# A change to a kernel

A Trainium2 kernel in raw Bass. Each change is traced through the code before it is run; then its result is given, and at the end why.

## The inputs

From the reference program:

~~~python
kernel_name = 'mk_flamingo_gated_d4_seqx_r8_3ce2c0'
~~~

The reference program's inputs, by name, type and shape:

~~~text
x: float32 [16, 128, 256]
fside_S2_0: float32 [128]
ctx_2048: float32 [16, 128, 256]
mask_BxS2_ik0: int32 [16, 128]
mask_BxSxS2_ff0: float32 [16, 128, 128]
g_xattn: float32 [4]
g_ffn: float32 [4]
L0_xattn_k: float32 [16, 256]
L0_ffn_gate_w: float32 [256, 32]
L0_ffn_w_gate: float32 [32, 256, 96]
L0_ffn_w_up: float32 [32, 256, 96]
L0_ffn_w_down: float32 [32, 96, 256]
L1_xattn_Wq: float32 [256, 256]
L1_xattn_bq: float32 [256]
L1_xattn_Wk: float32 [256, 256]
L1_xattn_bk: float32 [256]
L1_xattn_Wv: float32 [256, 256]
L1_xattn_bv: float32 [256]
L1_xattn_Wo: float32 [256, 256]
L1_xattn_bo: float32 [256]
L1_xattn_ln_gamma: float32 [256]
L1_xattn_ln_beta: float32 [256]
L1_xattn_residual_scale: float32 []
L1_ffn_W_gate: float32 [16, 256]
L1_ffn_W_qkv: float32 [768, 256]
L2_xattn_wq: float32 [256, 2048]
L2_xattn_wk: float32 [256, 512]
L2_xattn_wv: float32 [256, 512]
L2_xattn_wo: float32 [2048, 256]
L2_xattn_wk_ctx: float32 [256, 512]
L2_xattn_wv_ctx: float32 [256, 512]
L2_xattn_q_norm_w: float32 [128]
L2_xattn_k_norm_w: float32 [128]
L2_ffn_gate_w: float32 [1024, 256]
L2_ffn_gate_b: float32 [1024]
L2_ffn_val_w: float32 [1024, 256]
L2_ffn_val_b: float32 [1024]
L2_ffn_out_w: float32 [256, 1024]
L2_ffn_out_b: float32 [256]
L3_xattn_wq: float32 [256, 256]
L3_xattn_bq: float32 [256]
L3_xattn_wk: float32 [256, 256]
L3_xattn_bk: float32 [256]
L3_xattn_wv: float32 [256, 256]
L3_xattn_bv: float32 [256]
L3_xattn_wo: float32 [256, 256]
L3_xattn_bo: float32 [256]
L3_ffn_w12: float32 [8, 256, 256]
L3_ffn_w3: float32 [8, 256, 128]
L3_ffn_router_w: float32 [8, 256]
L3_ffn_expert_bias: float32 [8]
L3_ffn_sw1: float32 [1024, 256]
L3_ffn_sw2: float32 [1024, 256]
L3_ffn_sw3: float32 [256, 1024]
~~~

## The kernel

This version passes the check below. Parts that the changes do not touch are left out, as marked.

~~~python
from contextlib import ExitStack
import concourse.bass as bass
import numpy as np
from concourse import mybir
ALU = mybir.AluOpType
ACT = mybir.ActivationFunctionType
AX = mybir.AxisListType
F32 = mybir.dt.float32
BF16 = mybir.dt.bfloat16
I32 = mybir.dt.int32
U16 = mybir.dt.uint16
B, P, C = 16, 128, 256
# ... lines 13 to 187 left out
def phase_setup(nc, D, G):
    with Phase(nc, "setup") as ph:
# ... lines 190 to 195 left out
        def _(sp):
            def load(dst, src):
                n[0] += 16
                sp.dma_start(dst, src).then_inc(loaded, 16)
            load(g_raw[:, 0:4], D["g_xattn"].partition_broadcast(P))
            load(g_raw[:, 4:8], D["g_ffn"].partition_broadcast(P))
            load(G["ident"][:], D["c_ident"])
            load(G["identb"][:].bitcast(U16), D["c_identb"])
            load(G["minus_half"][:], D["c_minus_half"])
            load(G["eps"][:], D["c_eps"])
# ... lines 206 to 214 left out
def phase_hyena(nc, D, G):
    HG, HI = 16, 8
    with Phase(nc, "hyena") as ph:
# ... lines 218 to 222 left out
        with Phase(nc, "hyA") as pa:
# ... lines 224 to 310 left out
            def _(act):
                for b in range(B):
                    act.wait_ge(xT_ps, b + 1)
                    for dst, at in ((vT, 0), (ctxT, C)):
                        act.activation(dst[:, :, b * P:(b + 1) * P],
                                       pT[b % 2][:, at:at + C].rearrange("p (k t) -> p k t", k=KC),
                                       ACT.Copy).then_inc(evac, 1)
        with Phase(nc, "hyB") as pb:
# ... lines 319 to 335 left out
            def _(sp):
                G["load"](sp, "gate")
                G["load"](sp, "moe")
                G["load"](sp, "zero")
# ... lines 340 to 444 left out
class LaneSums:
    ROWS = 48
    COLS = 1024
    def __init__(self, ph, D, G):
        self.D, self.G = D, G
        self.part = [ph.sb(f"lanes{i}", [self.ROWS, 1 + self.COLS]) for i in range(2)]
        self.part_in = [ph.sem(f"lanes_in{i}") for i in range(2)]
        self.summed = ph.sem("lanes_summed")
    def load(self, sp, n):
        if n >= 2:
            sp.wait_ge(self.summed, n)
        sp.dma_start(self.part[n % 2][:, 1:1 + self.COLS], self.D["l2f_lanes"][:, n * self.COLS:(n + 1) * self.COLS]
                     ).then_inc(self.part_in[n % 2], 16)
# ... lines 458 to 515 left out
def phase_gating0(nc, D, G):
    NE, TOPK, SB = L0["NE"], L0["TOPK"], L0["SB"]
    CAP = 2 * (B * P * TOPK // NE)
    FLOOR = -3.0e38
    with Phase(nc, "gate0") as ph:
# ... lines 521 to 535 left out
        def turned(b):
# ... lines 537 to 549 left out
        def _(pe):
# ... lines 551 to 557 left out
            def scores(b):
# ... lines 559 to 561 left out
                for k in range(KC):
                    last = pe.matmul(logit(b), lhsT=turned(b)[:, k, :], rhs=G["l0_gate_w"][:, k, :],
# ... lines 564 to 582 left out
        def _(act):
            for b in range(B):
# ... lines 585 to 587 left out
                act.activation(turned(b), pT[b % 2][:, 0:C].rearrange("p (k t) -> p k t", k=KC),
# ... lines 589 to 615 left out
                                     ALU.subtract))
            dve.wait_ge(masks, 1)
            dve.wait_ge(ranks, 1)
            ch(dve.tensor_scalar(need[:], pC[:, 0:NE], 1.0 / P, 63.5 / P, ALU.mult, ALU.add))
            ch(dve.tensor_scalar(need[:], need[:], ROUND, -ROUND, ALU.add, ALU.add))
            ch(dve.tensor_tensor(prod[:], need[:].unsqueeze(1).to_broadcast([P, NE, NE]),
                                 below[:].rearrange("p (e f) -> p e f", e=NE), ALU.mult))
            ch(dve.tensor_reduce(offs[:], prod[:], AX.X, ALU.add))
            R = pR[:].rearrange("p (b e) -> p b e", e=NE)
            ch(dve.scalar_tensor_tensor(slot[:], R[:, 0:SB, :], 1.0, offs[:].unsqueeze(1).to_broadcast([P, SB, NE]),
                                        ALU.add, ALU.add))
            ch(dve.tensor_tensor(slot[:], slot[:], chosen[:, 0:SB, :], ALU.mult))
            ch(dve.scalar_tensor_tensor(until[:], need[:], float(P), offs[:], ALU.mult, ALU.add))
            dve.wait_ge(exp_done, 1)
            ch(dve.tensor_tensor(probs[:], probs[:], chosen[:], ALU.mult))
            ch(dve.tensor_reduce(red[:], probs[:], AX.X, ALU.add))
            ch(dve.reciprocal(rec[:], red[:]))
            ch(dve.tensor_tensor(probs[:], probs[:], bc(rec[:], NE), ALU.mult))
            dve.scalar_tensor_tensor(G["w_all"][:], R, float(CAP), probs[:], ALU.is_lt, ALU.mult)
L0 = {"NE": 32, "TOPK": 8, "SB": 9, "EARLY": 4, "HID": 96}
L0["NT"] = (L0["SB"] * P * L0["TOPK"] + L0["NE"] * (P - 1)) // P
def phase_l0_ffn(nc, D, G):
    NE, TOPK, SB, NT, HID = L0["NE"], L0["TOPK"], L0["SB"], L0["NT"], L0["HID"]
    CH, NC, KT, EC = 384, 8, 3, 4
    XR, YR, GR = 6, 3, 2
    early, late = range(SB, SB + L0["EARLY"]), range(SB + L0["EARLY"], B)
    items = ([("dense", b, c) for b in early for c in range(NC)] + [("routed", j, 0) for j in range(NT)]
             + [("dense", b, c) for b in late for c in range(NC)])
    Q, R0 = len(items), len(early) * NC
    R1 = R0 + NT
    turns = []
    for q in range(Q + 1):
        if R0 <= q + 2 < R1:
            turns.append(("routed", q + 2 - R0))
        if 0 < q:
            turns.append(("hidden", q - 1))
    at = {t: i for i, t in enumerate(turns)}
    outs = {}
    for kind, i, c in items:
        outs.setdefault((kind, i), len(outs))
    lastq = {(kind, i): q for q, (kind, i, c) in enumerate(items)}
    dense_q = [q for q, item in enumerate(items) if item[0] == "dense"]
    lane_at = {dense_q[3 * n + 2]: n for n in range(B)}
    combine_at = {R1 + 4 + 5 * b // 2: b for b in range(SB)}
    assert len(combine_at) == SB and max(combine_at) <= Q + 4
    weight_at = {2 + 2 * b: b for b in range(SB)}
    W = G["W"]
    with Phase(nc, "moe") as ph:
        pG, pU, pT, pO = ([ph.ps(f"{n}{i}") for i in range(2)] for n in ("pG", "pU", "pT", "pO"))
        act_g, hid, hidw = ([ph.sb(f"{n}{i}", [P, CH]) for i in range(2)] for n in ("act_g", "hid", "hidw"))
        hT = [ph.sb(f"hT{i}", [P, KT, P]) for i in range(2)]
        xg = [ph.sb(f"xg{i}", [P, C]) for i in range(XR)]
        xgT = [ph.sb(f"xgT{i}", [P, KC, P]) for i in range(2)]
        y = [ph.sb(f"y{i}", [P, C]) for i in range(YR)]
        yk_all = ph.sb("yk", [P, GR, TOPK * C])
        yk = [yk_all[:, i, :].rearrange("p (k c) -> p k c", k=TOPK) for i in range(GR)]
        slots, slot_i = ph.sb("slots", [P, SB, TOPK]), ph.sb("slot_i", [P, SB, TOPK], I32)
        weight, match = ph.sb("weight", [P, SB, TOPK]), ph.sb("match", [P, TOPK, NE])
        starts = ph.sb("starts", [1, NT])
        passed = yk_all[0:1, :, :].rearrange("p g c -> p (g c)")[:, 0:NT * NE].rearrange("p (j e) -> p j e", e=NE)
        owner, owner_i = ph.sb("owner", [1, NT]), ph.sb("owner_i", [1, NT], I32)
        dx, dy, slot, w_all, xnT = G["route_x"], G["route_y"], G["slot"], G["w_all"], G["xnT"]
        (const_in, steps, slotted, owners, turned, turn_read, gu_ps, silu_done, gated, ready, down_done, out_read,
         scattered, combined) = (
            ph.sem(n) for n in ("const_in", "steps", "slotted", "owners", "turned", "turn_read", "gu_ps", "silu_done",
                                "gated", "ready", "down_done", "out_read", "scattered", "combined"))
        xg_in, y_out = [ph.sem(f"xg_in{i}") for i in range(XR)], [ph.sem(f"y_out{i}") for i in range(YR)]
        yk_in = [ph.sem(f"yk_in{i}") for i in range(GR)]
        lanes = LaneSums(ph, D, G)
        block = ph.block()
        @block.sync
        def _(sp):
            def load(j):
                sp.dma_start(xg[j % XR][:], dx[j * P:(j + 1) * P, :]).then_inc(xg_in[j % XR], 16)
            sp.dma_start(starts[:], D["c_starts0"].unsqueeze(0)).then_inc(const_in, 16)
            lanes_early = len(early) * NC // 3
            lanes.load(sp, 0)
            lanes.load(sp, 1)
            for n in range(2, lanes_early + 1):
                lanes.load(sp, n)
# ... lines 696 to 708 stand in the diff
        @block.gpsimd
        def _(pool):
            pool.wait_ge(*G["zeroed"])
            pool.wait_ge(slotted, 1)
            for b in range(SB):
                for k in range(TOPK):
                    pool.wait_ge(gu_ps, 1 + 5 * (TOPK * b + k) // 12)
                    pool.indirect_dma_start(dx, bass.IndirectOffsetOnAxis(slot_i[:, b, k:k + 1], 0), G["xn_kept"][b][:],
                                            None).then_inc(scattered, 16)
            for r in range(YR):
                pool.wait_ge(y_out[r], 16 * len(range(r, NT, YR)))
            for b in range(SB):
                if b >= GR:
                    pool.wait_ge(combined, b - GR + 1)
                for k in range(TOPK):
                    pool.indirect_dma_start(yk[b % GR][:, k, :], None, dy,
                                            bass.IndirectOffsetOnAxis(slot_i[:, b, k:k + 1], 0)
                                            ).then_inc(yk_in[b % GR], 16)
        @block.tensor
        def _(pe):
            pe.wait_ge(*G["loaded"]["moe"])
            expert = {}
            def place(t):
                if t >= 2:
                    pe.wait_ge(turn_read, t - 1)
                return pT[t % 2]
            def turn_routed(j):
                bank = place(at["routed", j])
                pe.wait_ge(xg_in[j % XR], 16 * (j // XR + 1))
                for k in range(KC):
                    last = pe.transpose(bank[:, k * P:(k + 1) * P], xg[j % XR][:, k * P:(k + 1) * P], G["ident"][:])
                last.then_inc(turned, 1)
            def turn_hidden(q):
                bank = place(at["hidden", q])
                pe.wait_ge(ready, q + 1)
                if items[q][0] == "routed":
                    last = pe.transpose(bank[0:HID, 0:P], hidw[q % 2][:, 0:HID], G["ident"][:])
                else:
                    for k in range(KT):
                        last = pe.transpose(bank[:, k * P:(k + 1) * P], hidw[q % 2][:, k * P:(k + 1) * P],
                                            G["ident"][:])
                last.then_inc(turned, 1)
            def up(q):
                kind, i, c = items[q]
                if q >= 2:
                    pe.wait_ge(ready, q - 1)
                if kind == "dense":
                    for j, ps in enumerate((pG, pU)):
                        for k in range(KC):
                            w = W["e_gu"][:, k, :].rearrange("p (e t i) -> p e t i", t=2, i=HID)
                            last = pe.matmul(ps[q % 2][:, 0:CH].rearrange("p (e i) -> p e i", i=HID),
                                             lhsT=xnT[:, k, (i - SB) * P:(i - SB + 1) * P],
                                             rhs=w[:, c * EC:(c + 1) * EC, j, :], start=(k == 0), stop=(k == KC - 1))
                else:
                    if i == 0:
                        pe.wait_ge(owners, 1)
                        expert[0] = pe.value_load(owner_i[0:1, 0:1], min_val=0, max_val=NE - 1)
                    pe.wait_ge(turn_read, at["routed", i] + 1)
                    for k in range(KC):
                        last = pe.matmul(pG[q % 2][:, 0:2 * HID], lhsT=xgT[i % 2][:, k, :],
                                         rhs=W["e_gu"][:, k, bass.ds(expert[i] * 2 * HID, 2 * HID)], start=(k == 0),
                                         stop=(k == KC - 1))
                last.then_inc(gu_ps, 1)
                if kind == "routed" and i + 1 < NT:
                    expert[i + 1] = pe.value_load(owner_i[0:1, i + 1:i + 2], min_val=0, max_val=NE - 1)
            def down(q):
                kind, i, c = items[q]
                o = outs[kind, i]
                pe.wait_ge(turn_read, at["hidden", q] + 1)
                if c == 0 and o >= 2:
                    pe.wait_ge(out_read, o - 1)
                if kind == "dense":
                    for k in range(KT):
                        last = pe.matmul(pO[o % 2][:, 0:C], lhsT=hT[q % 2][:, k, :], rhs=W["e_down"][:, c * KT + k, :],
                                         start=(c == 0 and k == 0), stop=(c == NC - 1 and k == KT - 1))
                else:
                    w = W["e_downx"].rearrange("p k c -> p (k c)")[:, bass.ds(expert[i] * C, C)]
                    last = pe.matmul(pO[o % 2][:, 0:C], lhsT=hT[q % 2][0:HID, 0, :], rhs=w, start=True, stop=True)
                last.then_inc(down_done, 1)
            for q in range(Q + 2):
                if q < Q:
                    up(q)
# ... lines 791 to 797 left out
        def _(act):
            def evict_routed(j):
                t = at["routed", j]
                act.wait_ge(turned, t + 1)
# ... lines 802 to 805 left out
            def evict_hidden(q):
                t = at["hidden", q]
                act.wait_ge(turned, t + 1)
                if q >= 2:
                    act.wait_ge(down_done, q - 1)
                if items[q][0] == "routed":
# ... lines 812 to 815 left out
            def silu(q):
                n = HID if items[q][0] == "routed" else CH
# ... lines 818 to 829 left out
        def _(dve):
# ... lines 831 to 838 left out
            def own():
                dve.wait_ge(const_in, 16)
                ch(dve.tensor_tensor(passed, bc(starts[:], NE),
                                     G["until"][0:1, :].unsqueeze(1).to_broadcast([1, NT, NE]), ALU.is_ge))
                ch(dve.tensor_reduce(owner[:], passed, AX.X, ALU.add))
                dve.tensor_scalar(owner_i[:], owner[:], float(NE - 1), None, ALU.min).then_inc(owners, 1)
            def multiply(q):
                kind, i, c = items[q]
                dve.wait_ge(silu_done, q + 1)
                if q >= 2:
                    dve.wait_ge(turned, at["hidden", q - 2] + 1)
                if kind == "routed":
# ... lines 851 to 859 left out
            def finish(q):
# ... lines 861 to 865 left out
                if kind == "routed":
# ... lines 867 to 872 left out
            def combine(b):
# ... lines 874 to 877 left out
                dve.sem_inc(combined, 1)
            lanes.start(dve)
# ... lines 880 to 883 left out
            for q in range(Q + 5):
# ... lines 885 to 894 left out
                if q in lane_at:
                    lanes.vector(dve, lane_at[q], lane_at[q] % 2)
                if q in combine_at:
                    combine(combine_at[q])
            lanes.finish(dve)
# ... lines 900 to 945 left out
def phase_l1_attention(nc, D, G):
    W = G["W"]
    with Phase(nc, "l1x") as ph:
# ... lines 949 to 979 left out
        def _(sp):
            sp.dma_start(mask_i[:], D["mask_T"]).then_inc(mask_in, 16)
            G["load"](sp, "l2")
            G["load"](sp, "l2f")
# ... lines 984 to 1577 left out
def phase_l2_attention(nc, D, G):
    W, x_all = G["W"], G["x_all"]
    D4 = 4 * P
    with Phase(nc, "l2x") as ph:
# ... lines 1582 to 1604 left out
        names = ("const_in", "tables", "cT_ready", "proj_ps", "sq_done", "mul_done", "rms_steps", "add_done",
                 "krows_ready", "turned", "turn_read", "v_ps", "v_read", "sc_ps", "max_steps", "nb_ready", "exp_done",
# ... lines 1607 to 1640 left out
        def _(pe):
# ... lines 1642 to 1653 left out
            def trans(b, p, u):
# ... lines 1655 to 1664 left out
                last.then_inc(S["turned"], 1)
# ... lines 1666 to 1758 left out
        def _(act):
# ... lines 1760 to 1766 left out
            def evacuate(b, p, u):
                act.wait_ge(S["turned"], 6 * b + u + 1)
# ... lines 1769 to 1869 left out
        def _(dve):
# ... lines 1871 to 1891 left out
            def key_norm(b, p, u):
# ... lines 1893 to 1899 left out
                after(dve, S["turned"], 6 * b + (u if u else -4))
# ... lines 1901 to 1967 left out
def phase_l2_ffn(nc, D, G):
    W, gam = G["W"], G["w_mean"]
    HID = 1024
    HT = HID // P
    with Phase(nc, "l2f") as ph:
# ... lines 1973 to 1995 left out
        def _(sp):
            for n in ("gate_b", "val_b", "out_b"):
                sp.dma_start(rows[n][:], D[f"L2_{n}"].partition_broadcast(P)).then_inc(const_in, 16)
            G["load"](sp, "l3f")
# ... lines 2000 to 2096 left out
def phase_l3_ffn(nc, D, G, out):
    NE, TOPK, CH, NC = 8, 2, 256, 4
    NT = (B * P * TOPK + NE * (P - 1)) // P
    EARLY, PACE0 = 10, 10
    FLOOR, XR, YR, GR = -3.0e38, 8, 3, 4
    items = ([("shared", b, c) for b in range(EARLY) for c in range(NC)] + [("routed", j, 0) for j in range(NT)]
             + [("shared", b, c) for b in range(EARLY, B) for c in range(NC)])
    Q, R0 = len(items), EARLY * NC
    R1 = R0 + NT
# ... lines 2106 to 2108 left out
    for q in range(Q + 1):
        if R0 <= q + 2 < R1:
            turns.append(("routed", q + 2 - R0))
# ... lines 2112 to 2114 left out
    at = {t: i for i, t in enumerate(turns)}
# ... lines 2116 to 2119 left out
    with Phase(nc, "l3f") as ph:
# ... lines 2121 to 2125 left out
        below, starts = ph.sb("below", [P, NE * NE]), ph.sb("starts", [P, NT])
# ... lines 2127 to 2134 left out
        passed, owner, owner_i = ph.sb("passed", [1, NT, NE]), ph.sb("owner", [1, NT]), ph.sb("owner_i", [1, NT], I32)
        act_g, hid = ([ph.sb(f"{n}{i}", [P, CH]) for i in range(2)] for n in ("act_g", "hid"))
        hT = [ph.sb(f"hT{i}", [P, KC, P]) for i in range(2)]
        xg = [ph.sb(f"xg{i}", [P, C]) for i in range(XR)]
# ... lines 2139 to 2143 left out
        (const_in, logits, exp_done, steps, chosen, ranked, owners, slotted, turned, turn_read, gu_ps,
         silu_done, hid_done, down_done, out_read, scattered, combined, stored) = (
            ph.sem(n) for n in ("const_in", "logits", "exp_done", "steps", "chosen", "ranked", "owners",
                                "slotted", "turned", "turn_read", "gu_ps", "silu_done", "hid_done", "down_done",
                                "out_read", "scattered", "combined", "stored"))
        xg_in, y_out = [ph.sem(f"xg_in{i}") for i in range(XR)], [ph.sem(f"y_out{i}") for i in range(YR)]
# ... lines 2150 to 2157 left out
        def _(sp):
            def load(j):
                sp.dma_start(xg[j % XR][:], dx[j * P:(j + 1) * P, :]).then_inc(xg_in[j % XR], 16)
# ... lines 2161 to 2167 left out
            for j in range(XR):
                load(j)
            for j in range(NT):
                sp.wait_ge(out_read, outs["routed", j] + 1)
                sp.dma_start(dy[j * P:(j + 1) * P, :], y[j % YR][:]).then_inc(y_out[j % YR], 16)
                if j + XR < NT:
                    sp.wait_ge(turned, at["routed", j] + 1)
                    load(j + XR)
            for b in range(B):
                sp.wait_ge(combined, b + 1)
# ... lines 2178 to 2180 left out
        def _(pool):
# ... lines 2182 to 2189 left out
            for r in range(YR):
                pool.wait_ge(y_out[r], 16 * len(range(r, NT, YR)))
            for b in range(B):
                if b >= GR:
                    pool.wait_ge(combined, b - GR + 1)
# ... lines 2195 to 2200 left out
        def _(pe):
# ... lines 2202 to 2207 left out
            def turn_x(b):
                bank = place(at["x", b])
# ... lines 2210 to 2212 left out
                last.then_inc(turned, 1)
            def turn_routed(j):
                bank = place(at["routed", j])
                pe.wait_ge(xg_in[j % XR], 16 * (j // XR + 1))
                for k in range(KC):
                    last = pe.transpose(bank[:, k * P:(k + 1) * P], xg[j % XR][:, k * P:(k + 1) * P], G["ident"][:])
                last.then_inc(turned, 1)
            def turn_hidden(q):
                bank = place(at["hidden", q])
# ... lines 2222 to 2225 left out
                last.then_inc(turned, 1)
            def up(q):
                kind, i, c = items[q]
                xT, n = sources(q)
                if kind == "shared":
                    cols = slice(2 * CH * c, 2 * CH * (c + 1))
                    pe.wait_ge(turn_read, at["x", i] + 1)
                else:
# ... lines 2234 to 2237 left out
                    pe.wait_ge(turn_read, at["routed", i] + 1)
# ... lines 2239 to 2244 left out
            def down(q):
                kind, i, c = items[q]
                o, n = outs[kind, i], sources(q)[1] // P
                pe.wait_ge(turn_read, at["hidden", q] + 1)
# ... lines 2249 to 2258 left out
            def scores(b):
                pe.wait_ge(turn_read, at["x", b] + 1)
# ... lines 2261 to 2295 left out
        def _(act):
            def evict_x(b):
                t = at["x", b]
                act.wait_ge(turned, t + 1)
                act.activation(xnT[:, :, b * P:(b + 1) * P], pT[t % 2][:, 0:C].rearrange("p (k t) -> p k t", k=KC),
                               ACT.Copy).then_inc(turn_read, 1)
            def evict_routed(j):
                t = at["routed", j]
                act.wait_ge(turned, t + 1)
# ... lines 2305 to 2308 left out
            def evict_hidden(q):
                t, n = at["hidden", q], sources(q)[1]
                act.wait_ge(turned, t + 1)
# ... lines 2312 to 2337 left out
        def _(dve):
# ... lines 2339 to 2376 left out
            def route_owners():
                ch(dve.scalar_tensor_tensor(until[:], need[:], float(P), offs[:], ALU.mult, ALU.add))
                ch(dve.tensor_tensor(passed[:], bc(starts[0:1, :], NE), until[0:1, :].unsqueeze(1).to_broadcast([1, NT, NE]),
# ... lines 2380 to 2392 left out
            def gated(q):
                _, n = sources(q)
                dve.wait_ge(silu_done, q + 1)
                if q >= 2:
                    dve.wait_ge(turned, at["hidden", q - 2] + 1)
                dve.tensor_tensor(hid[q % 2][:, 0:n], act_g[q % 2][:, 0:n], pA[q % 3][:, n:2 * n],
                                  ALU.mult).then_inc(hid_done, 1)
            def finish(q):
# ... lines 2401 to 2405 left out
                if kind == "routed":
# ... lines 2407 to 2414 left out
            def combine(b):
# ... lines 2416 to 2421 left out
                dve.sem_inc(combined, 1)
# ... lines 2423 to 2452 left out
def program(nc, D, out):
    with ExitStack() as top:
# ... lines 2455 to 2470 left out
        def cut(t, at, k, n):
            return t[:, at:at + k * n].rearrange("p (k n) -> p k n", k=k)
# ... lines 2473 to 2475 left out
        rows = P * L0["NT"]
        G["route_x"], G["route_y"] = (nc.dram_tensor(n, (rows, C), F32).ap() for n in ("route_x", "route_y"))
        G["zeroed"] = (sems["zero"], 16)
        at = 0
        for name, k, n in BIG_L2:
            W[name] = cut(big, at, k, n)
            at += k * n
        G["l2f_all"] = big[:, at - 3 * Ternary.COLS:at]
# ... lines 2484 to 2486 left out
        at = 0
        for name, k, n in BIG_L3:
            W[name] = cut(big, at, k, n)
            at += k * n
        at = 0
        for name, k, n in SMALL:
            W[name] = cut(small, at, k, n)
            at += k * n
        G["l0_gate_w"] = W["L0_ffn_gate_w"]
        G["W"] = W
        def load(sp, what):
            if what == "moe":
                for n in ("e_gu", "e_down", "e_downx"):
                    sp.dma_start(W[n], D[n]).then_inc(sems["moe"], 16)
            if what in ("l2", "l2f", "l3f"):
                for n in {"l2": BIG_L2[:6], "l2f": BIG_L2[6:], "l3f": BIG_L3}[what]:
                    sp.dma_start(W[n[0]], D[n[0]]).then_inc(sems[what], 16)
            if what == "zero":
                sp.dma_start(G["route_x"].rearrange("(j p) c -> p j c", p=P),
                             D["c_zero"].unsqueeze(1).to_broadcast([P, L0["NT"], C])).then_inc(sems["zero"], 16)
            if what == "gate":
                sp.dma_start(W["L0_ffn_gate_w"], D["L0_ffn_gate_w"]).then_inc(sems["gate"], 16)
            if what == "small":
                for name, k, n in SMALL[1:]:
                    src = D[name].partition_broadcast(P) if k == 1 else D[name]
                    dst = W[name][:, 0, :] if k == 1 else W[name]
                    sp.dma_start(dst, src).then_inc(sems["small"], 16)
        G["load"] = load
        phase_setup(nc, D, G)
        phase_hyena(nc, D, G)
        with Phase(nc, "moe_data") as md:
            SB, NE = L0["SB"], L0["NE"]
# ... lines 2519 to 2546 left out
def constants():
# ... lines 2548 to 2552 left out
    return {
# ... lines 2554 to 2570 left out
        "c_starts0": (P * np.arange(L0["NT"])).astype(np.float32),
# ... lines 2572 to 2628 left out
~~~

## The check

Each version is built for the chip and then run in the instruction-level simulator with its race detector on. The run must end, and the outputs must be finite and agree with the reference within bounds. A version can fail by a data race, a semaphore race, a deadlock, NaN or inf, wrong values, a read of memory that it has not written, or a refusal by the build. The simulator fills memory that was never written with NaN and refuses most reads of bytes that still belong to an earlier tile.

## Change 1, to the kernel above

~~~diff
--- before.py
+++ after.py
@@ -696,13 +696,17 @@
             sp.wait_ge(scattered, 16 * TOPK * SB)
             for j in range(XR):
                 load(j)
+            for j in range(4):
+                sp.wait_ge(turned, at["routed", j] + 1)
+                load(j + XR)
             for j in range(NT):
+                if j + 4 + XR < NT:
+                    sp.wait_ge(turned, at["routed", j + 4] + 1)
+                    load(j + 4 + XR)
                 sp.wait_ge(out_read, outs["routed", j] + 1)
                 sp.dma_start(dy[j * P:(j + 1) * P, :], y[j % YR][:]).then_inc(y_out[j % YR], 16)
-                if j + XR < NT:
-                    sp.wait_ge(turned, at["routed", j] + 1)
-                    load(j + XR)
             sp.wait_ge(down_done, R1)
+            sp.wait_ge(combined, 1)
             G["load"](sp, "small")
             for n in range(lanes_early + 1, B):
                 lanes.load(sp, n)
~~~

### Trace

1. Hunk by hunk.
   - Added prologue: four trips waiting on `turned`, then `load(j + XR)` into `xg` slots, incrementing `xg_in`.
   - Main loop, added: `load(j + 4 + XR)` behind `turned` for routed `j + 4`, placed before the `out_read` wait and the `dy` store (`y`, `y_out`).
   - Main loop, removed: the old `load(j + XR)` and its `turned` wait after the store.
   - Added after `down_done`: `sp.wait_ge(combined, 1)`, before the "small" load and the late `lanes.load` calls.

2. Constants. `NT` = (9·128·8 + 32·127)//128 = 13280//128 = 103. `SB` = 9, `EARLY` = 4, so early is 9..12 and late is 13..15. `R0` = 4·8 = 32, `R1` = 135, `Q` = 135 + 24 = 159. `XR` = 6, `YR` = 3.

3. Are all routed blocks loaded exactly once? Before the prologue: 0..5. Prologue: 6..9. Main loop: `j + 10 < 103`, so j = 0..92 loads 10..102. Each is loaded once and in rising order, so the per-slot count `16 * (j // XR + 1)` still matches.

4. Is a slot overwritten too early? Prologue j=0 loads block 6 into slot 0 after `turned` reaches `at["routed", 0] + 1`. Main j=0 loads block 10 into slot 4, last held by block 4, behind routed 4. Middle j=50: block 60, slot 0, previous block 54 = j+4. Last j=92: block 102, slot 0, previous block 96. The increment sits on the last transpose of the block, and the Trainium skill's TensorE page says matmuls complete in program order. PE also waited for the earlier `xg_in` count before transposing, so two DMAs on one slot's semaphore never overlap. Closed by `sp.wait_ge(turned, at["routed", j + 4] + 1)`.

5. Can the store delayed behind `turned` of routed j+4 lock up? `turns` places routed j+4 at q = 32 + j + 2. There `up(q)` needs `ready` q-1, the product of item q-2 = routed j. A `y` slot first depends on store j when routed j+3 is finished. That is item q = 35 + j, whose `up` follows the transpose of routed j+4 on PE. Thus the transpose does not need that finish through PE. DVE would have to reach the finish of item 35+j before multiplying item 32+j to break this; an output cannot be finished before its own item's `down`, which follows those multiplies. For the prologue, routed 3 is turned at q = 33, before any routed output is needed. No cycle appears in the printed lines.

6. Do the stores still follow their data? `sp.wait_ge(out_read, outs["routed", j] + 1)` still stands directly before each `dma_start`, and the `y_out` totals per slot are unchanged. Pool's wait `16 * len(range(r, NT, YR))` is met by SP before it reaches the new `combined` wait.

7. Who raises `combined`? `combine(b)` on DVE, ending in `dve.sem_inc(combined, 1)`. `combine_at` = {R1 + 4 + 5b//2: b}, so b=0 runs in DVE trip q = 139.

8. What does DVE need before trip 139? `lane_at = {dense_q[3 * n + 2]: n}`. The first 32 entries of `dense_q` are q = 0..31; entry 32 is q = 135. Lane n=10 uses entry 32, trip 135. Lane n=11 uses entry 35, trip 138. Lane n=12 uses entry 38, trip 141. So `lanes.vector(dve, 11, 1)` stands one trip before the first `combine`.

9. Who loads lane 11? `lanes_early` = 4·8//3 = 10, so `range(2, lanes_early + 1)` issues 2..10 at the start. Lanes 11..15 come from `for n in range(lanes_early + 1, B)`, now behind `sp.wait_ge(combined, 1)`. Previously only `down_done` at 135 stood there, and that does not require trip 138.

10. Does `lanes.vector` wait for its load? Its body is left out. The class raises `part_in[n % 2]` by 16 for each load, and a consumer of `part[1]` for lane 11 needs load 11's data; the passing kernel has no other printed order between that DMA and the read. With that wait, DVE stops in trip 138 for lane 11, SP stops at `combined >= 1` before issuing lane 11, and `combined` is raised only in trip 139. The cycle is closed on every schedule, since both streams run in order. Pool has no part in breaking it: its gathers fill `yk` but do not raise `combined`.

11. The "small" load itself is only later than before, so it adds no earlier overwrite.

12. Weighing: the reordered prefetch holds. The new `combined` wait makes SP depend on DVE trip 139 while DVE trip 138 depends on SP's later lane 11 load. The forecast is a deadlock near the end of this phase, certain on every schedule given the wait inside `lanes.vector`.

Verdict before the run: it deadlocks (chance of passing: 3 in 100).

### Result

The version deadlocked.

~~~text
DeadlockException: Deadlock detected!
simulate(): machine quiescent with 39 timeline(s) still parked — deadlock:
  core 0 I-10137: parked on SemWait { wait: SyncWait { sync_type: semaphore, id: 138, ant_name: Some("moe_lanes_in1"), wait_mode: sem_ge_imm, wait_value: Some(96), wait_reg: None }, receive_overhead_ns: 11 }
  core 0 I-1993: parked on SemWait { wait: SyncWait { sync_type: semaphore, id: 125, ant_name: Some("moe_combined"), wait_mode: sem_ge_imm, wait_value: Some(1), wait_reg: None }, receive_overhead_ns: 0 }
  core 0 I-2370: parked on SemWait { wait: SyncWait { sync_type: semaphore, id: 125, ant_name: Some("moe_combined"), wait_mode: sem_ge_imm, wait_value: Some(1), wait_reg: None }, receive_overhead_ns: 8 }
  core 0 I-7693: parked on SemWait { wait: SyncWait { sync_type: semaphore, id: 121, ant_name: Some("moe_ready"), wait_mode: sem_ge_imm, wait_value: Some(140), wait_reg: None }, receive_overhead_ns: 29 }
[cut]
~~~

## Trying a fix

Steps 8 to 10 found it. `moe_lanes_in1` at 96 is the sixth load of `part[1]`, lane 11; `moe_combined` at 1 matches SP's new wait in front of it. The late lane loads must precede that wait, which can still hold back "small".

~~~diff
--- before.py
+++ after.py
@@ -707,8 +707,8 @@
                 sp.dma_start(dy[j * P:(j + 1) * P, :], y[j % YR][:]).then_inc(y_out[j % YR], 16)
             sp.wait_ge(down_done, R1)
+            for n in range(lanes_early + 1, B):
+                lanes.load(sp, n)
             sp.wait_ge(combined, 1)
             G["load"](sp, "small")
-            for n in range(lanes_early + 1, B):
-                lanes.load(sp, n)
         @block.gpsimd
         def _(pool):
~~~

Lane 11 is now issued without any need for `combined`, so DVE can pass trip 138 and reach the first combine in trip 139. Lanes 12 to 15 keep their `summed` waits, and "small" follows the first combine as the change intended. The risk is a left-out consumer inside this phase that needs "small" before the later lanes are summed, which seems unlikely. The deeper prefetch keeps its slot guards, so a pass is expected. Chance of passing: 92 in 100.

The patched version passed the check.

The run confirms that issuing the late lanes first cures the deadlock; the patched version was not run on a chip. "The late lane loads must precede that wait" is too wide: only lane 11 must, as lane 12 is used in trip 141, after the first combine. Under the patch "small" also waits behind `summed` at 15. The body that raises `summed` is left out; if the vector queue raises it as it sums the lanes, 15 is reached only after trip 139, and the `combined` wait then holds back nothing more. Loading only lane 11 before the wait is another place. That no left-out line needs "small" earlier was a guess.

## Why change 1 failed

A wait on an in-order queue must not stand before work that its own signal depends on; the rule comes from the code. Before change 1 only `down_done` at `R1` stood there, which the vector queue's trip 138 does not have to precede. A chip would hang too, since each queue waits in its own order for an increment that never comes (not run).

The trace in hindsight. Steps 7 to 10 decided it, and they hold. Step 10 rested on the left-out body of `lanes.vector`; the message settles that it waits for its lane's load. The step 5 argument that the moved prefetch makes no cycle is supported by the patched version, which keeps those lines and passed. No second fault showed.

To carry over. When a wait is added ahead of loads on an in-order queue, find the consumer's trip for each load behind it and the trip that raises the semaphore to the awaited count. If the same queue consumes one of those loads and raises the semaphore, and the consumer's trip comes first, the two queues deadlock. The same holds where the raise depends on that consumer through other queues.
